# A change to a kernel

A Trainium2 kernel in Tile. Each change is traced through the code before it is run; then its result is given, and at the end why.

## The inputs

From the reference program:

~~~python
kernel_name = 'mk_adj_ffn_d2_adj_256_47e885'
~~~

The reference program's inputs, by name, type and shape:

~~~text
x: float32 [4096, 256]
adj: float32 [4096, 4096]
L0_gnn_gcn_w: float32 [256, 256]
L0_gnn_gcn_b: float32 [256]
L0_gnn_ln_g: float32 [256]
L0_gnn_ln_b: float32 [256]
L0_gnn_w_in: float32 [256, 1024]
L0_gnn_conv_w: float32 [512, 4]
L0_gnn_conv_b: float32 [512]
L0_gnn_w_xp: float32 [512, 48]
L0_gnn_w_dt: float32 [16, 512]
L0_gnn_b_dt: float32 [512]
L0_gnn_A_log: float32 [512, 16]
L0_gnn_D_skip: float32 [512]
L0_gnn_w_out: float32 [512, 256]
L0_ffn_gate_w: float32 [256, 8]
L0_ffn_gate_b: float32 [8]
L0_ffn_W1: float32 [8, 256, 512]
L0_ffn_b1: float32 [8, 512]
L0_ffn_W2: float32 [8, 512, 256]
L0_ffn_b2: float32 [8, 256]
L1_gnn_W_proj: float32 [256, 256]
L1_gnn_b_proj: float32 [256]
L1_gnn_W_gcn: float32 [256, 256]
L1_gnn_b_gcn: float32 [256]
L1_ffn_router_w1: float32 [256, 128]
L1_ffn_router_b1: float32 [128]
L1_ffn_router_w2: float32 [128, 6]
L1_ffn_router_b2: float32 [6]
L1_ffn_expert_w1: float32 [6, 256, 256]
L1_ffn_expert_b1: float32 [6, 256]
L1_ffn_expert_w2: float32 [6, 256, 256]
L1_ffn_expert_b2: float32 [6, 256]
L1_ffn_expert_w3: float32 [6, 256, 256]
L1_ffn_expert_b3: float32 [6, 256]
~~~

## The kernel

This version passes the check below. Parts that the changes do not touch are left out, as marked.

~~~python
from contextlib import ExitStack
import concourse.bass as bass
import concourse.tile as tile
from concourse import mybir
from concourse.bass import ds
from concourse.masks import make_identity, make_upper_triangular
from concourse._compat import with_exitstack
F32 = mybir.dt.float32
BF16 = mybir.dt.bfloat16
I32 = mybir.dt.int32
AF = mybir.ActivationFunctionType
ALU = mybir.AluOpType
AX = mybir.AxisListType
PSUM = bass.MemoryType.PSUM
DRAM = bass.MemoryType.DRAM
P = 128
CW = 512
TPC = CW // P
TR = 256
EPS = 1e-5
TOPK = 700
@with_exitstack
def kernel_body(ctx: ExitStack, tc: tile.TileContext, out: bass.AP, **a):
    nc = tc.nc
    x, adj, adjT = a["x"], a["adj"], a["adjT"]
    N, D = x.shape
    DB = D // P
    NT = N // P
    NC = N // CW
    DI = a["L0_gnn_w_out"].shape[0]
    MB = DI // P
    NS = a["L0_gnn_A_log"].shape[2]
    R = a["L0_gnn_w_dt"].shape[0]
    KC = a["L0_gnn_conv_w"].shape[2]
    E0 = a["L0_ffn_gate_w"].shape[2]
    HB = a["L0_ffn_b1"].shape[2]
    E1 = a["L1_ffn_router_w2"].shape[1]
    def tokens(ap, c):
        return ap[c * CW:(c + 1) * CW, :].rearrange("(t p) d -> p t d", p=P)
    const = ctx.enter_context(tc.tile_pool(name="const", bufs=1))
    small = ctx.enter_context(tc.tile_pool(name="small", bufs=3))
    dram = ctx.enter_context(tc.tile_pool(name="dram", bufs=1, space=DRAM))
    ident = const.tile([P, P], F32, name="ident")
    make_identity(nc, ident)
    mhalf = const.tile([P, 8], F32, name="mhalf")
    nc.gpsimd.memset(mhalf, -0.5)
    cmax = const.tile([1, NC], F32, name="cmax")
    x1d = [dram.tile([CW, D], F32, name=f"x1d{c}") for c in range(NC)]
    def load(pool, src, name, eng=None):
        t = pool.tile(list(src.shape), F32, name=name)
        (eng or nc.sync).dma_start(t, src)
        return t
    def load_bcast(pool, vec, name):
        t = pool.tile([P, vec.shape[1]], F32, name=name)
        nc.sync.dma_start(t, vec.to_broadcast([P, vec.shape[1]]))
        return t
    def layernorm(src, dst):
        T = src.shape[1]
        st = small.tile([P, T, 6], F32, name="ln_st")
        mv = small.tile([P, T, 2], F32, name="ln_mv")
        rs = small.tile([P, T], F32, name="ln_rs")
# ... lines 62 to 71 left out
    def transpose_chunk(psum, tag, src, evac):
        for k in range(DB):
            ps = psum.tile([P, CW], F32, name="ps_tr", tag=tag)
            for t in range(TPC):
                nc.tensor.transpose(ps[:, t * P:(t + 1) * P], src[:, t, k * P:(k + 1) * P], ident)
            evac(k, ps)
    def router(ps, bias_b, E, rev, renorm, oh, wv):
        T = ps.shape[1]
        lg = small.tile([P, T, E], F32, name="rt_lg")
        nc.vector.tensor_tensor(lg, ps, bias_b.unsqueeze(1).to_broadcast([P, T, E]), ALU.add)
        sh = [P, T, E]
        red = small.tile([P, T, 6], F32, name="rt_red")
        def col(i):
            return red[:, :, i:i + 1]
        nc.vector.tensor_reduce(col(0), lg, AX.X, ALU.max)
        nc.vector.tensor_tensor(lg, lg, col(0).to_broadcast(sh), ALU.subtract)
# ... lines 88 to 90 left out
        p = small.tile(sh, F32, name="rt_p")
# ... lines 92 to 94 left out
        for i in range(2):
# ... lines 96 to 101 left out
            if i == 0:
                q2 = small.tile(sh, F32, name="rt_q")
                nc.vector.scalar_tensor_tensor(q2, hots[0], -4.0, p, ALU.mult, ALU.add)
                q = q2
        if not renorm:
            nc.vector.tensor_copy(wv, red[:, :, 2:4])
        else:
# ... lines 109 to 113 left out
    def make_rev(pool, T, E, name):
        t = pool.tile([P, T, E], F32, name=name)
        for e in range(E):
            nc.gpsimd.memset(t[:, :, e:e + 1], float(E - e))
        return t
    def layer_T(psum, tag, xT, w, func, bias, dst, kb, mb):
        for m in range(mb):
            ps = psum.tile([P, CW], F32, name="ps_lt", tag=tag)
            for k in range(kb):
                nc.tensor.matmul(
                    ps, w[:, k, m * P:(m + 1) * P], xT[:, k, :], start=(k == 0), stop=(k == kb - 1)
                )
            nc.scalar.activation(dst[:, m, :], ps, func, bias=bias[:, m:m + 1])
    def after(later, earlier):
        tc.add_manual_dep(
            later.ins, earlier.ins.name,
            mybir.DependencyInfo(mybir.DependencyClass.Sync, mybir.DependencyReason.DATA),
            reason="rows written by several transfers",
        )
    class Dispatch:
        def __init__(self, pool, E, name, rb):
            self.E, self.pool, self.name, self.rb = E, pool, name, rb
            self.G = G = 2 * rb * TPC
            self.nb = nb = NC // rb
            self.K = 2 * N // TR + E - 1
            self.C = self.K * TR // P
            self.wv = pool.tile([P, NT, 2], F32, name=f"{name}_wv")
            self.hi = pool.tile([P, nb, G], F32, name=f"{name}_hi")
            self.lo = {}
            self.src = pool.tile([P, self.C], I32, name=f"{name}_src")
            self.dst = pool.tile([P, self.C], I32, name=f"{name}_dst")
            self.xd = dram.tile([N, D], F32, name=f"{name}_xd")
            self.ys = dram.tile([2 * N + self.K * TR, D], F32, name=f"{name}_ys")
            self.count = pool.tile([P, 1, E], F32, name=f"{name}_count")
# ... lines 148 to 150 left out
            for b in range(nb):
                t = pool.tile([P, G + 1, E], BF16, name=f"{name}_oh{b}")
# ... lines 153 to 155 left out
            self.group = pool.tile([P, nb, G], BF16, name=f"{name}_group")
# ... lines 157 to 163 left out
        def start(self):
            nc.gpsimd.memset(self.count, 0.0)
        def hots(self, b):
            return self.oh[b][:, :self.G, :].rearrange("p (t i) e -> p t i e", i=2)
        def place(self, b, psum, tag, pool):
            E, G = self.E, self.G
            oh = self.oh[b]
            ps = psum.tile([P, CW], F32, name="ps_pl", tag=tag)
            nc.tensor.matmul(
                ps[:, :(G + 1) * E], tri, oh.rearrange("p g e -> p (g e)"), start=True, stop=False
            )
            for g in range(G):
                nc.tensor.matmul(
                    ps[:, (g + 1) * E:(G + 1) * E], ones,
                    oh[:, g:g + 1, :].to_broadcast([P, G - g, E]),
                    start=False, stop=(g == G - 1),
                )
            at = small.tile([P, G + 1, E], F32, name="pl_at")
# ... lines 182 to 184 left out
            one = small.tile([P, G, E], F32, name="pl_one")
            row = small.tile([P, G], F32, name="pl_row")
            rowi = small.tile([P, G], I32, name="pl_rowi")
            loi = small.tile([P, G], I32, name="pl_loi")
            nc.vector.tensor_tensor(one, at[:, :G, :], oh[:, :G, :], ALU.mult)
            nc.vector.tensor_reduce(row, one, AX.X, ALU.add)
            nc.vector.tensor_copy(rowi, row)
            nc.vector.tensor_scalar(loi, rowi, P - 1, None, ALU.bitwise_and)
            nc.vector.tensor_scalar(rowi, rowi, P.bit_length() - 1, None, ALU.arith_shift_right)
            nc.vector.tensor_copy(row, loi)
            nc.vector.tensor_copy(self.hi[:, b, :], rowi)
            if b not in self.lo:
                self.lo[b] = pool.tile([P, G, P], BF16, name=f"{self.name}_lo{b}", bufs=1)
            nc.vector.tensor_tensor(
                self.lo[b], iota.unsqueeze(1).to_broadcast([P, G, P]),
                row.unsqueeze(2).to_broadcast([P, G, P]), ALU.is_equal,
            )
        def tables(self, psum, tp, biases):
            E, K, G, C, name = self.E, self.K, self.G, self.C, self.name
            nt = small.tile([P, E], F32, name="tb_nt", bufs=1)
            nti = small.tile([P, E], I32, name="tb_nti", bufs=1)
            ct = small.tile([P, 1, E], F32, name="tb_ct", bufs=1)
            base = small.tile([P, 1, E], F32, name="tb_base", bufs=1)
            nc.vector.tensor_scalar(nt, self.count[:, 0, :], float(TR - 1), None, ALU.add)
            nc.vector.tensor_copy(nti, nt)
            nc.vector.tensor_scalar(nti, nti, TR.bit_length() - 1, None, ALU.arith_shift_right)
            nc.vector.tensor_copy(nt, nti)
            nc.vector.tensor_tensor_scan(ct[:, 0, :], onesf[:, :E], nt, 0.0, ALU.mult, ALU.add)
            nc.vector.tensor_tensor(base[:, 0, :], ct[:, 0, :], nt, ALU.subtract)
            nc.vector.tensor_scalar(base, base, float(TR // P), None, ALU.mult)
            tmp = tp.tile([P, K, E], F32, name="tb_tmp", bufs=1)
            ge = tp.tile([P, K, E + 1], F32, name="tb_ge", bufs=1)
            ex = tp.tile([P, K], F32, name="tb_ex", bufs=1)
            self.exps = self.pool.tile([P, K], I32, name=f"{name}_exps")
            nc.vector.memset(ge[:, :, 0:1], 1.0)
            nc.vector.tensor_tensor(
                ge[:, :, 1:], iota[:, :K].unsqueeze(2).to_broadcast([P, K, E]),
                ct.to_broadcast([P, K, E]), ALU.is_ge,
            )
            nc.vector.tensor_reduce(ex, ge[:, :, 1:], AX.X, ALU.add)
            nc.vector.tensor_scalar(ex, ex, float(E - 1), None, ALU.min)
            nc.vector.tensor_copy(self.exps, ex)
            nc.vector.tensor_tensor(ge[:, :, :E], ge[:, :, :E], ge[:, :, 1:], ALU.subtract)
            ps = psum.tile([P, CW], F32, name="ps_inv", tag="pl")
            for b in range(self.nb):
                one = small.tile([P, G, E], F32, name="pl_one")
                shift = small.tile([P, G], F32, name="pl_row")
                eq = tp.tile([P, 2, G, C], BF16, name="tb_eq")
                hot = tp.tile([P, G, C], BF16, name="tb_hot")
                nc.vector.tensor_tensor(
                    one, self.oh[b][:, :G, :], base.to_broadcast([P, G, E]), ALU.mult
                )
                nc.vector.tensor_reduce(shift, one, AX.X, ALU.add)
                nc.vector.tensor_tensor(shift, shift, self.hi[:, b, :], ALU.add)
                nc.vector.tensor_tensor(
                    hot, iota[:, :C].unsqueeze(1).to_broadcast([P, G, C]),
                    shift.unsqueeze(2).to_broadcast([P, G, C]), ALU.is_equal,
                )
                nc.vector.tensor_scalar(eq[:, 0], hot, part1, None, ALU.mult)
                nc.vector.tensor_tensor(
# ... lines 245 to 252 left out
            inv = tp.tile([P, 2, C], F32, name="tb_inv", bufs=1)
            grp = tp.tile([P, C], I32, name="tb_grp", bufs=1)
            no = tp.tile([P, C], F32, name="tb_no", bufs=1)
            tok = tp.tile([P, C], F32, name="tb_tok", bufs=1)
# ... lines 257 to 264 left out
            for n, b in enumerate(biases):
                bk = self.pool.tile([P, b.shape[2], K], F32, name=f"{name}_b{n}")
                for m in range(b.shape[2]):
                    nc.vector.tensor_tensor(
                        tmp, ge[:, :, :E],
                        b[:, :, m].unsqueeze(1).to_broadcast([P, K, E]), ALU.mult,
                    )
                    nc.vector.tensor_reduce(bk[:, m, :], tmp, AX.X, ALU.add)
                out.append(bk)
            nc.vector.scalar_tensor_tensor(
                tok, inv[:, 1, :], float(P), inv[:, 0, :], ALU.mult, ALU.add
            )
            nc.vector.tensor_scalar(tok, tok, -1.0, None, ALU.add)
            nc.vector.tensor_scalar(no, inv[:, 0, :], 0.0, None, ALU.is_equal)
            nc.vector.tensor_scalar(inv[:, 1, :], iota[:, :C], float(P), part1, ALU.mult, ALU.add)
            nc.vector.tensor_scalar(inv[:, 1, :], inv[:, 1, :], float(2 * N), None, ALU.add)
            nc.vector.tensor_tensor(no, no, inv[:, 1, :], ALU.mult)
            nc.vector.tensor_tensor(tok, tok, no, ALU.add)
            nc.vector.tensor_copy(self.dst, tok)
            return out
        def fetch(self, k, xk):
            for j in range(TR // P):
                c = k * (TR // P) + j
                nc.gpsimd.indirect_dma_start(
                    out=xk[:, j, :], out_offset=None, in_=self.xd[:, :],
                    in_offset=bass.IndirectOffsetOnAxis(ap=self.src[:, c:c + 1], axis=0),
                )
        def put(self, k, yk):
            for j in range(TR // P):
                c = k * (TR // P) + j
                s_ = nc.gpsimd.indirect_dma_start(
                    out=self.ys[:, :],
                    out_offset=bass.IndirectOffsetOnAxis(ap=self.dst[:, c:c + 1], axis=0),
                    in_=yk[:, j, :], in_offset=None,
                )
                for o in self.sent[-3:]:
                    tc.declare_no_dep(s_.ins, o.ins, reason="distinct rows")
                if len(self.sent) > 3:
                    after(s_, self.sent[-4])
                self.sent.append(s_)
        def expert(self, k):
            return nc.values_load(
                self.exps[0:1, k:k + 1], engines=[mybir.EngineType.SP],
                min_val=0, max_val=self.E - 1,
                skip_runtime_bounds_check_because="clamped to the last expert",
            )
    class Route:
        def __init__(self, dp, psum, tags, pool, lo_pool, fm, source, logits, bias_b, renorm):
            self.dp, self.psum, self.tags, self.pool, self.lo_pool = dp, psum, tags, pool, lo_pool
            self.source, self.logits, self.bias_b, self.renorm = source, logits, bias_b, renorm
            self.ps = {}
            self.fm = fm
        def prepare(self, b):
            dp, E, T = self.dp, self.dp.E, self.dp.rb * TPC
            xn = self.pool.tile([P, T, D], F32, name="xn_r")
            layernorm(self.source[:, b * T:(b + 1) * T, :], xn)
            for i in range(dp.rb):
                xT = self.pool.tile([P, DB, CW], F32, name="xnT_r", tag="fm", bufs=self.fm)
                xi = xn[:, i * TPC:(i + 1) * TPC, :]
                nc.sync.dma_start(tokens(dp.xd, b * dp.rb + i), xi)
                transpose_chunk(
                    self.psum, self.tags[0], xi, lambda k, ps: nc.scalar.copy(xT[:, k, :], ps)
                )
                xT = self.logits(xT)
                if i == 0:
                    ps_l = self.psum.tile([P, CW], F32, name="ps_rt", tag=self.tags[1])
                w, kb = self.logits.w, self.logits.kb
                for t in range(TPC):
                    o = (i * TPC + t) * E
                    for k in range(kb):
                        nc.tensor.matmul(
                            ps_l[:, o:o + E], xT[:, k, t * P:(t + 1) * P], w[:, k, :],
                            start=(k == 0), stop=(k == kb - 1),
                        )
            self.ps[b] = ps_l
        def choose(self, b):
            dp, E, T = self.dp, self.dp.E, self.dp.rb * TPC
            router(
                self.ps.pop(b)[:, :T * E].rearrange("p (t e) -> p t e", e=E), self.bias_b, E,
                dp.rev, self.renorm, dp.hots(b), dp.wv[:, b * T:(b + 1) * T, :],
            )
            dp.place(b, self.psum, self.tags[2], self.lo_pool)
    class Logits:
        def __init__(self, w, kb, hidden=None):
            self.w, self.kb, self.hidden = w, kb, hidden
        def __call__(self, xT):
            return xT if self.hidden is None else self.hidden(xT)
    def expert_tiles(dp, psum, pool, weights, bias_out, layers, kb_out):
        ps_h, ps_o, ps_t = psum
        prev = None
        def finish(k, w, bk, hT):
            ps = ps_o.tile([P, 2, D], F32, name="ps_y")
            for j in range(2):
                for m in range(kb_out):
                    nc.tensor.matmul(
                        ps[:, j, :], hT[:, m, j * P:(j + 1) * P], w[:, m, :],
                        start=(m == 0), stop=(m == kb_out - 1),
                    )
            yk = pool.tile([P, 2, D], F32, name="yk", bufs=3)
            nc.vector.tensor_tensor(yk, ps, bk.unsqueeze(1).to_broadcast([P, 2, D]), ALU.add)
            dp.put(k, yk)
        def layer(w, xT, mb, func, bias, name):
            hT = pool.tile([P, mb, TR], F32, name=name)
            for mm in range(mb // 2):
                ps = ps_h.tile([P, 2, TR], F32, name="ps_h")
                for j in range(2):
                    m = 2 * mm + j
                    for d in range(DB):
                        nc.tensor.matmul(
                            ps[:, j, :], w[:, d, m * P:(m + 1) * P], xT[:, d, :],
                            start=(d == 0), stop=(d == DB - 1),
                        )
                    nc.scalar.activation(hT[:, m, :], ps[:, j, :], func, bias=bias[:, m])
            return hT
        for k in range(dp.K):
            e = dp.expert(k)
            xk = pool.tile([P, 2, D], F32, name="xk", bufs=4)
            dp.fetch(k, xk)
            ws = []
            for n, (src, shape) in enumerate(weights):
                w = pool.tile(shape, F32, name=f"wk{n}", bufs=3)
                nc.sync.dma_start(w, src(e))
                ws.append(w)
            bk = pool.tile([P, D], F32, name="bk", bufs=3)
            nc.sync.dma_start(bk, bias_out[ds(e, 1), :].to_broadcast([P, D]))
            ps = ps_t.tile([P, DB, TR], F32, name="ps_xt")
            for d in range(DB):
                for j in range(2):
                    nc.tensor.transpose(
                        ps[:, d, j * P:(j + 1) * P], xk[:, j, d * P:(d + 1) * P], ident
                    )
            hT = pool.tile([P, DB, TR], F32, name="xkT")
            nc.vector.tensor_copy(hT, ps)
            for n, (mb, func, bias) in enumerate(layers):
                hT = layer(ws[n], hT, mb, func, bias[:, :, k:k + 1], f"hk{n}")
                if n == 0 and prev is not None:
                    finish(*prev)
            prev = (k, ws[-1], bk, hT)
        finish(*prev)
    def combine(dp, pool, c, src, dst):
        yg = []
        for i in range(2):
            yg.append(pool.tile([P, TPC, D], F32, name="yg", bufs=3))
            ld = nc.sync.dma_start(yg[i], tokens(dp.ys, i * NC + c))
            for o in dp.sent[-4:]:
                after(ld, o)
        for t in range(TPC):
            s_ = c * TPC + t
            for i in range(2):
                nc.vector.scalar_tensor_tensor(
                    dst[:, s_, :], yg[i][:, t, :], dp.wv[:, s_, i:i + 1], (src, dst)[i][:, s_, :],
                    ALU.mult, ALU.add,
                )
    with ExitStack() as s1:
        wp = s1.enter_context(tc.tile_pool(name="w_gnn0", bufs=1))
        w1p = s1.enter_context(tc.tile_pool(name="work1", bufs=1))
        w2p = s1.enter_context(tc.tile_pool(name="work2", bufs=2))
        adp = s1.enter_context(tc.tile_pool(name="adj0", bufs=3))
        ps_pt = s1.enter_context(tc.tile_pool(name="ps_pt", bufs=1, space=PSUM))
        ps_y = s1.enter_context(tc.tile_pool(name="ps_y", bufs=2, space=PSUM))
        ps_a = s1.enter_context(tc.tile_pool(name="ps_a", bufs=2, space=PSUM))
        ps_m = s1.enter_context(tc.tile_pool(name="ps_m", bufs=3, space=PSUM))
        xl = wp.tile([P, NT, D], F32, name="xl")
        for c in range(NC):
            nc.sync.dma_start(xl[:, c * TPC:(c + 1) * TPC, :], tokens(x, c))
            sl = xl[:, c * TPC:(c + 1) * TPC, :]
            layernorm(sl, sl)
        gcn_w = load(wp, a["L0_gnn_gcn_w"], "gcn_w")
# ... lines 433 to 443 left out
        w_out = wp.tile([P, MB, D], F32, name="w_out")
# ... lines 445 to 447 left out
        carry = wp.tile([P, MB, KC - 1], F32, name="carry")
        state = wp.tile([P, MB, NS], F32, name="state")
        dD = wp.tile([P, MB, P], F32, name="dD")
# ... lines 451 to 454 left out
        H = MB // 2
        GS = NS // 2
        STEPS = H * 2 * GS
        W = R + 2 * NS
        HW = CW // 2
        PE_RATIO = 1.1
        FILL = {11: 8, 12: 2, 18: 3, 20: 2, 21: 6, 22: 1, 24: 40}
        PIECE, PE_STEP, DVE_STEP = 1.0, 2.0, 4.2
        PE_COST = {"gcn": 2, "turn": 0.8, "xz": 2, "project": 2, "dt": 1}
        DVE_COST = {"biased": 0.8, "stats": 1.4, "conv": 2.6, "soft": 2.7}
        psts, fronts = {}, {}
        def propagation(c):
            halves = psts[c] = []
            for r0 in range(c * CW, c * CW + CW, HW):
                pt = ps_pt.tile([P, DB, HW], F32, name="pt")
                for j4 in range(NT // 4):
                    at = adp.tile([P, 4, HW], F32, name="at")
# ... lines 472 to 485 left out
                pts = w1p.tile([P, DB, HW], F32, name="pts", bufs=2)
# ... lines 487 to 489 left out
        class Front:
            PLAN = {
# ... lines 492 to 500 left out
            EARLY = {
# ... lines 502 to 504 left out
            def __init__(self, c):
                self.c = c
                self.pts = psts.pop(c)
                self.h = w1p.tile([P, TPC, D], F32, name="h")
                self.st = small.tile([P, TPC, 6], F32, name="ln_st")
                self.mv = small.tile([P, TPC, 2], F32, name="ln_mv")
                self.rs = small.tile([P, TPC], F32, name="ln_rs")
                self.nm = small.tile([P, TPC], F32, name="ln_nm")
                self.ps, self.psy = {}, {}
            def at(self, i, plan=None):
                for name in (plan or self.PLAN).get(i, ()):
                    name, *arg = name.split()
                    getattr(self, "do_" + name)(*map(int, arg))
            def psum(self, key, shape=(P, CW)):
                self.ps[key] = ps_m.tile(list(shape), F32, name=f"ps_{key[0]}", tag="m")
                return self.ps[key]
            def do_gcn(self, hh):
                ps = self.psum(("gcn", hh), (P, 2, D))
                for j in range(2):
                    for k in range(DB):
                        nc.tensor.matmul(
                            ps[:, j, :], self.pts[hh][:, k, j * P:(j + 1) * P], gcn_w[:, k, :],
                            start=(k == 0), stop=(k == DB - 1),
                        )
            def do_biased(self, hh):
                hs = self.h[:, 2 * hh:2 * hh + 2, :]
                nc.vector.tensor_tensor(
                    hs, self.ps.pop(("gcn", hh)), gcn_b.unsqueeze(1).to_broadcast([P, 2, D]),
                    ALU.add,
                )
                nc.scalar.activation(hs, hs, AF.Relu)
            def do_stats(self, hh):
                for t in range(2 * hh, 2 * hh + 2):
                    nc.vector.bn_stats(self.st[:, t, :], self.h[:, t, :])
                    nc.vector.bn_aggr(self.mv[:, t, :], self.st[:, t, :])
            def do_root(self):
                nc.vector.tensor_scalar(self.rs, self.mv[:, :, 1], EPS, None, ALU.add)
                nc.gpsimd.tensor_tensor(self.rs, self.rs, mhalf[:, :TPC], ALU.pow)
            def do_normal(self):
                nc.vector.scalar_tensor_tensor(
                    self.nm, self.mv[:, :, 0], -1.0, self.rs, ALU.mult, ALU.mult
                )
                for t in range(TPC):
                    nc.scalar.activation(
                        self.h[:, t, :], self.h[:, t, :], AF.Identity, bias=self.nm[:, t:t + 1],
                        scale=self.rs[:, t:t + 1],
                    )
            def do_turn(self, k):
                ps = self.psum(("turn", k))
                for t in range(TPC):
                    nc.tensor.transpose(
                        ps[:, t * P:(t + 1) * P], self.h[:, t, k * P:(k + 1) * P], ident
                    )
            def do_turned(self, k):
                if k == 0:
                    self.hT = w1p.tile([P, DB, CW], F32, name="hT", tag="hl")
                nc.scalar.activation(
                    self.hT[:, k, :], self.ps.pop(("turn", k)), AF.Identity,
                    bias=ln_b[:, k:k + 1], scale=ln_g[:, k:k + 1],
                )
            def do_xz(self, m):
                if m == MB:
                    self.xc = w1p.tile([P, MB, KC - 1 + CW], F32, name="xc", tag="tmp")
                    self.us = w2p.tile([P, 2 * MB, CW], F32, name="us")
                    nc.scalar.copy(self.xc[:, :, :KC - 1], carry)
                ps = self.psum(("xz", m))
                for k in range(DB):
                    nc.tensor.matmul(
                        ps, w_in[:, k, m * P:(m + 1) * P], self.hT[:, k, :],
                        start=(k == 0), stop=(k == DB - 1),
                    )
            def do_in(self, m):
                ps = self.ps[("xz", m)]
                if m < MB:
                    nc.scalar.copy(self.xc[:, m, KC - 1:], ps)
                    nc.scalar.activation(
                        ps, self.xc[:, m, :CW], AF.Identity,
                        bias=conv_b[:, m:m + 1], scale=conv_w[:, m, 0:1],
                    )
                    if m == MB - 1:
                        nc.scalar.copy(carry, self.xc[:, :, CW:])
                else:
                    nc.scalar.copy(self.us[:, m, :], ps)
            def do_conv(self, m):
                ps = self.ps.pop(("xz", m))
                for k in range(1, KC):
                    nc.vector.scalar_tensor_tensor(
                        ps if k < KC - 1 else self.us[:, m, :], self.xc[:, m, k:k + CW],
                        conv_w[:, m, k:k + 1], ps, ALU.mult, ALU.add,
                    )
            def do_silu(self, i):
                part = self.us[:, MB:, :] if i == 2 else self.us[:, i * H:i * H + H, :]
                nc.scalar.activation(part, part, AF.Silu)
            def do_project(self, half):
                if half == 0:
                    self.psum(("dbc", 0))
                ps = self.ps[("dbc", 0)]
                for m in range(half * H, half * H + H):
                    nc.tensor.matmul(
                        ps[:W, :], w_xp[:, m, :], self.us[:, m, :],
                        start=(m == 0), stop=(m == MB - 1),
                    )
            def do_scatter(self):
                self.dbc = w1p.tile([W, CW], F32, name="dbc")
                nc.scalar.copy(self.dbc, self.ps.pop(("dbc", 0))[:W, :])
                self.bcd = dram.tile([2 * NS, CW], F32, name=f"bcd{self.c}")
                nc.sync.dma_start(self.bcd, self.dbc[R:W, :])
            def do_dt(self, m):
                if m == 0:
                    self.dt = [w2p.tile([P, H, CW], F32, name="dt", bufs=3) for _ in range(2)]
                    self.du = [w2p.tile([P, H, CW], F32, name="du", bufs=3) for _ in range(2)]
                    self.t1 = w1p.tile([P, 2, H, CW], F32, name="t1", tag="tmp")
                    self.lg = w1p.tile([P, 2, H, CW], F32, name="lg", tag="hl")
                nc.tensor.matmul(
                    self.psum(("dt", m)), w_dt[:, m * P:(m + 1) * P], self.dbc[:R, :],
                    start=True, stop=True,
                )
            def do_abs(self, m):
                ps = self.ps.pop(("dt", m))
                a, b = divmod(m, H)
                nc.scalar.activation(self.du[a][:, b, :], ps, AF.Abs, bias=b_dt[:, m:m + 1])
                nc.scalar.activation(self.dt[a][:, b, :], ps, AF.Relu, bias=b_dt[:, m:m + 1])
            def do_exp(self):
                for a in range(2):
                    nc.scalar.activation(self.du[a], self.du[a], AF.Exp, scale=-1.0)
            def do_plus(self):
                for a in range(2):
                    nc.scalar.activation(self.t1[:, a], self.du[a], AF.Identity, bias=1.0)
            def do_log(self):
                for a in range(2):
                    nc.scalar.activation(self.lg[:, a], self.du[a], AF.Ln, bias=1.0)
# ... lines 636 to 652 left out
        def keep_gated(c):
            yd = dram.tile([P, MB, CW], F32, name=f"yd{c}")
            nc.sync.dma_start(yd, fronts[c].us[:, :MB, :])
            return yd
        class Tail:
            def __init__(self, c, hh, kept=None):
                self.c, self.hh, self.kept = c, hh, kept
                self.xr = None
                self.todo = [lambda: self.product(0), lambda: self.product(1), self.put]
            @staticmethod
            def step(tails):
                if tails:
                    tails[0].todo.pop(0)()
                    if len(tails) > 1 and tails[1].xr is None:
                        tails[1].fetch()
                    if not tails[0].todo:
                        tails.pop(0)
            def fetch(self):
                self.xr = w2p.tile([P, 2, D], F32, name="xr")
                rows = tokens(x, self.c)[:, 2 * self.hh:2 * self.hh + 2, :]
                nc.sync.dma_start(self.xr, rows)
                if self.kept is None:
                    self.y = fronts[self.c].us[:, :MB, self.hh * HW:(self.hh + 1) * HW]
                else:
                    self.y = adp.tile([P, 4, HW], F32, name="at")
                    nc.sync.dma_start(self.y, self.kept[:, :, self.hh * HW:(self.hh + 1) * HW])
            def product(self, j):
                if self.xr is None:
                    self.fetch()
                if j == 0:
                    self.ps = ps_m.tile([P, 2, D], F32, name="ps_out", tag="m")
                for m in range(MB):
                    nc.tensor.matmul(
                        self.ps[:, j, :], self.y[:, m, j * P:(j + 1) * P], w_out[:, m, :],
                        start=(m == 0), stop=False,
                    )
                nc.tensor.matmul(self.ps[:, j, :], ident, self.xr[:, j, :], start=False, stop=True)
            def put(self):
                nc.scalar.copy(self.xr, self.ps)
                rows = tokens(x1d[self.c], 0)[:, 2 * self.hh:2 * self.hh + 2, :]
                nc.sync.dma_start(rows, self.xr)
        class Step:
            def __init__(self, c, i):
                self.c, self.i = c, i
                self.half, r = divmod(i, 2 * GS)
                self.g, self.mi = divmod(r, 2)
                self.m = 2 * self.half + self.mi
                self.f = fronts[c]
                self.diagonal = c >= NC - 2
            def inputs(self, prev):
                if self.mi == 0:
                    self.bb = w2p.tile([P, 2, CW], F32, name="bb")
                    self.cb = w2p.tile([P, 2, CW], F32, name="cb")
                    for t, r0 in ((self.bb, 2 * self.g), (self.cb, NS + 2 * self.g)):
                        nc.sync.dma_start(t, self.f.bcd[r0:r0 + 2, :].partition_broadcast(P))
                else:
                    self.bb, self.cb = prev.bb, prev.cb
                self.db = w2p.tile([P, 2, CW], F32, name="db")
                nc.gpsimd.tensor_tensor(
# ... lines 712 to 714 left out
            def decay(self, j):
                n = 2 * self.g + j
                da = ps_a.tile([P, CW], F32, name="da")
                nc.scalar.activation(
                    da, self.f.dt[self.half][:, self.mi, :], AF.Exp, scale=negA[:, self.m, n:n + 1]
                )
                return da
            def scan(self, j, da):
                n = 2 * self.g + j
                nc.vector.tensor_tensor_scan(
                    self.db[:, j, :], da, self.db[:, j, :], state[:, self.m, n:n + 1],
                    ALU.mult, ALU.add,
                )
            def product(self):
                nc.scalar.copy(
                    state[:, self.m, 2 * self.g:2 * self.g + 2], self.db[:, :, CW - 1]
                )
                self.hc = w2p.tile([P, 2, CW], F32, name="hc", bufs=6)
                nc.vector.tensor_tensor(self.hc, self.db, self.cb, ALU.mult)
            def total(self):
                f, m = self.f, self.m
                if self.g == 0:
                    f.psy[m] = ps_y.tile([P, CW], F32, name="psy")
                    if self.diagonal:
                        nc.tensor.matmul(
                            f.psy[m], dD[:, m, :], f.us[:, m, :], start=True, stop=False
                        )
                for j in range(2):
                    n = 2 * self.g + j
                    nc.tensor.matmul(
                        f.psy[m], ident, self.hc[:, j, :],
                        start=(n == 0 and not self.diagonal), stop=(n == NS - 1),
                    )
            def gate(self):
                f, m = self.f, self.m
                if self.g == GS - 1:
                    ps, u = f.psy.pop(m), f.us[:, m, :]
                    if not self.diagonal:
                        nc.vector.scalar_tensor_tensor(
                            ps, u, d_skip[:, m:m + 1], ps, ALU.mult, ALU.add
                        )
                    nc.vector.tensor_tensor(u, ps, f.us[:, MB + m, :], ALU.mult)
        with tc.manual_schedule(engines={
            mybir.EngineType.PE, mybir.EngineType.DVE, mybir.EngineType.Activation,
            mybir.EngineType.Pool,
        }):
# ... lines 761 to 772 left out
            def advance(k=1):
                for _ in range(k):
                    next(prop, None)
# ... lines 776 to 790 left out
            for n in range(NC * STEPS):
# ... lines 792 to 804 left out
                if i == 8:
                    fr = Front(c + 1) if c + 1 < NC else None
                    prop = propagation(c + 2) if c + 2 < NC else iter(())
                if i == STEPS - 1 and fr is not None:
                    fr.at(i, Front.EARLY)
                nxt = Step(*divmod(n + 1, STEPS)) if n + 1 < NC * STEPS else None
                if nxt is not None:
                    nxt.inputs(cur)
                old, das = das, []
                for j in range(2):
                    cur.scan(j, old[j])
                    if nxt is not None:
                        das.append(nxt.decay(j))
                if 7 < i < STEPS - 1 and fr is not None:
                    fr.at(i, Front.EARLY)
                cur.product()
# ... lines 821 to 824 left out
                if i in (7, 23):
                    advance()
                if i > 7 and fr is not None:
                    fr.at(i)
                Tail.step(tails)
# ... lines 830 to 840 left out
    keep = ctx.enter_context(tc.tile_pool(name="keep", bufs=1))
    x2 = keep.tile([P, NT, D], F32, name="x2")
    gn = keep.tile([P, NT, D], F32, name="gn")
    b_gcn = load(keep, a["L1_gnn_b_gcn"], "b_gcn")
    b_gcn_b = load_bcast(keep, a["L1_gnn_b_gcn_row"], "b_gcn_b")
    onesf = keep.tile([P, P], F32, name="onesf")
    nc.gpsimd.memset(onesf, 1.0)
    ones = keep.tile([P, P], BF16, name="ones_b")
    nc.gpsimd.memset(ones, 1.0)
    tri = keep.tile([P, P], BF16, name="tri")
    make_upper_triangular(nc, tri, 1.0, diag=False)
    iota = keep.tile([P, P], F32, name="iota")
    nc.vector.tensor_tensor_scan(iota, onesf, onesf, -1.0, ALU.mult, ALU.add)
    part1 = keep.tile([P, 1], F32, name="part1")
    nc.vector.tensor_reduce(part1, tri, AX.X, ALU.add)
    nc.vector.tensor_scalar(part1, part1, -1.0, float(P), ALU.mult, ALU.add)
    wp = ctx.enter_context(tc.tile_pool(name="w_ffn0", bufs=1))
    with ExitStack() as s2:
# ... lines 859 to 862 left out
        b1 = load(wp, a["L0_ffn_b1"], "b1")
        dp = Dispatch(wp, E0, "d0", 2)
        w_proj = load(wp, a["L1_gnn_W_proj"], "w_proj")
        b_proj = load(wp, a["L1_gnn_b_proj"], "b_proj")
        w_gcn = load(wp, a["L1_gnn_W_gcn"], "w_gcn")
        with ExitStack() as st:
            tp = st.enter_context(tc.tile_pool(name="tiles0", bufs=2))
            with ExitStack() as sr:
                rp = sr.enter_context(tc.tile_pool(name="route0", bufs=2))
                ps_r = sr.enter_context(tc.tile_pool(name="ps_r0", bufs=2, space=PSUM))
                rt = Route(
                    dp, ps_r, ("tr", "rt", "pl"), rp, rp, 2, x2, Logits(gate_w, DB), gate_b, False
                )
                rt.prepare(0)
                for b in range(dp.nb):
                    if b + 1 < dp.nb:
                        rt.prepare(b + 1)
                    rt.choose(b)
                (b1k,) = dp.tables(ps_r, rp, [b1])
            expert_tiles(
                dp,
                [st.enter_context(tc.tile_pool(name=n, bufs=f, space=PSUM))
                 for n, f in (("ps_h0", 3), ("ps_o0", 2), ("ps_t0", 2))],
                tp,
                [
                    (lambda e: a["L0_ffn_W1"][ds(e, 1)].rearrange("o (k p) h -> p (o k) h", p=P),
                     [P, DB, HB * P]),
                    (lambda e: a["L0_ffn_W2"][ds(e, 1)].rearrange("o (k p) d -> p (o k) d", p=P),
                     [P, HB, D]),
                ],
                a["L0_ffn_b2"], [(HB, AF.Gelu, b1k)], HB,
            )
        keep1 = ctx.enter_context(tc.tile_pool(name="keep1", bufs=1))
        x3 = keep1.tile([P, NT, D], F32, name="x3")
        rw1 = load(keep1, a["L1_ffn_router_w1"], "rw1")
        rb1 = load(keep1, a["L1_ffn_router_b1"], "rb1")
        rw2 = load(keep1, a["L1_ffn_router_w2"].rearrange("p (k e) -> p k e", k=1), "rw2")
        rb2 = load_bcast(keep1, a["L1_ffn_router_b2"], "rb2")
        eb1 = load(keep1, a["L1_ffn_expert_b1"], "eb1")
        eb2 = load(keep1, a["L1_ffn_expert_b2"], "eb2")
        dp1 = Dispatch(keep1, E1, "d1", 1)
        def route1(pool, psum, tags, fm):
            def hidden(xT):
                rh = pool.tile([P, 1, CW], F32, name="rh", bufs=1)
                layer_T(psum, tags[0], xT, rw1, AF.Relu, rb1, rh, DB, 1)
                return rh
            return Route(
                dp1, psum, tags, pool, keep1, fm, x3, Logits(rw2, 1, hidden), rb2, True
            )
        adp = s2.enter_context(tc.tile_pool(name="adj1", bufs=4))
        wk = s2.enter_context(tc.tile_pool(name="work_g1", bufs=2))
        ps_f = s2.enter_context(tc.tile_pool(name="ps_f", bufs=2, space=PSUM))
        ps_m = s2.enter_context(tc.tile_pool(name="ps_m1", bufs=4, space=PSUM))
        def node_features(c):
            xn = wk.tile([P, TPC, D], F32, name="xn", tag="xn_r")
            layernorm(x2[:, c * TPC:(c + 1) * TPC, :], xn)
            xT = wk.tile([P, DB, CW], F32, name="xnT2", tag="fm", bufs=4)
            transpose_chunk(ps_m, "m", xn, lambda k, ps: nc.scalar.copy(xT[:, k, :], ps))
            h2 = wk.tile([P, DB, CW], F32, name="h2", tag="fm", bufs=4)
            layer_T(ps_m, "m", xT, w_proj, AF.Tanh, b_proj, h2, DB, DB)
            for hh in range(TPC // 2):
                ps = ps_m.tile([P, 2, D], F32, name="ps_gn", tag="m")
# ... lines 925 to 933 left out
        def propagate1(c, before):
            pf = ps_f.tile([P, DB, CW], F32, name="pf")
            cnt = wk.tile([P, 2, CW], BF16, name="cnt", bufs=1)
            for j2 in range(NT // 2):
                before(j2)
                at = adp.tile([P, 2, CW], F32, name="at1")
                f = adp.tile([P, 2, CW], F32, name="f1")
# ... lines 941 to 960 left out
            pc = ps_m.tile([P, CW], F32, name="pc", tag="m")
# ... lines 962 to 964 left out
            fT = wk.tile([P, DB, CW], F32, name="fT", tag="fm", bufs=4)
            for k in range(DB):
                nc.scalar.activation(fT[:, k, :], pf[:, k, :], AF.Relu, bias=b_gcn[:, k:k + 1])
            for hh in range(TPC // 2):
                ps = ps_m.tile([P, 2, D], F32, name="ps_ft", tag="m")
# ... lines 970 to 977 left out
        def features_of(j2):
            if j2 % (TPC // 2) == 0:
                c = j2 // (TPC // 2)
                combine(dp, wk, c, x2, x2)
                node_features(c)
        early = route1(wk, ps_m, ("m", "m", "m"), 4)
        def route_of(c):
            def step(j2):
                if j2 == 2:
                    early.prepare(c)
                elif j2 == 6:
                    early.choose(c)
            return step
        for c in range(NC):
            propagate1(c, route_of(c - 1) if c > 0 else features_of)
    most = small.tile([1, 1], F32, name="most", bufs=1)
    mosti = small.tile([1, 1], I32, name="mosti", bufs=1)
    nc.vector.tensor_reduce(most, cmax, AX.X, ALU.max)
    nc.vector.tensor_copy(mosti, most)
    many = nc.values_load(mosti[0:1, 0:1], min_val=0, max_val=N)
    with ExitStack() as s3:
        gp = s3.enter_context(tc.tile_pool(name="topk", bufs=1))
        ps_t = s3.enter_context(tc.tile_pool(name="ps_t", bufs=2, space=PSUM))
        ps_m = s3.enter_context(tc.tile_pool(name="ps_m2", bufs=1, space=PSUM))
        with tc.If(many > TOPK):
            with tc.For_i(0, NT, 1) as i:
                f = gp.tile([P, N], F32, name="f_all")
# ... lines 1005 to 1008 left out
                one = gp.tile([P, N], BF16, name="one_all")
                nc.gpsimd.memset(one, 1.0)
                eq = gp.tile([P, N], BF16, name="eq")
                pre = gp.tile([P, N], F32, name="pre")
                th = gp.tile([P, 1], I32, name="th")
                cand = gp.tile([P, 1], I32, name="cand")
                ge = gp.tile([P, 1], I32, name="ge")
                cnt = gp.tile([P, 1], F32, name="cnt")
# ... lines 1017 to 1035 left out
                pr = ps_m.tile([P, D], F32, name="ps_row")
                for j4 in range(NT // 4):
                    ps = ps_t.tile([P, 4, P], F32, name="ps_ta")
                    fT = gp.tile([P, 4, P], F32, name="fT_all", bufs=2)
# ... lines 1040 to 1048 left out
                row = gp.tile([P, D], F32, name="row")
                xrow = gp.tile([P, D], F32, name="xrow")
                nc.sync.dma_start(xrow, x2[:, ds(i, 1), :].rearrange("p o d -> p (o d)"))
                nc.vector.tensor_tensor(row, pr, b_gcn_b, ALU.add)
                nc.vector.tensor_scalar(row, row, 0.0, None, ALU.max)
                nc.vector.tensor_tensor(row, row, xrow, ALU.add)
                nc.sync.dma_start(x3[:, ds(i, 1), :].rearrange("p o d -> p (o d)"), row)
            dp1.start()
            again = route1(gp, ps_t, ("ps_ta", "ps_ta", "ps_ta"), 1)
            for c in range(NC - 1):
                again.prepare(c)
                again.choose(c)
    with ExitStack() as s4:
        with ExitStack() as st:
            tp = st.enter_context(tc.tile_pool(name="tiles1", bufs=2))
            with ExitStack() as sr:
                rp = sr.enter_context(tc.tile_pool(name="route1", bufs=2))
                ps_r = sr.enter_context(tc.tile_pool(name="ps_r1", bufs=2, space=PSUM))
                rt = route1(rp, ps_r, ("tr", "rt", "pl"), 1)
                rt.prepare(NC - 1)
                rt.choose(NC - 1)
                b1k, b2k = dp1.tables(ps_r, rp, [eb1, eb2])
            expert_tiles(
                dp1,
                [st.enter_context(tc.tile_pool(name=n, bufs=f, space=PSUM))
                 for n, f in (("ps_h1", 3), ("ps_o1", 2), ("ps_t1", 2))],
                tp,
                [
                    (lambda e, i=i: a[f"L1_ffn_expert_w{i}"][:, ds(e, 1)].rearrange(
                        "p o k h -> p (o k) h"), [P, DB, D])
                    for i in (1, 2, 3)
                ],
                a["L1_ffn_expert_b3"], [(DB, AF.Relu, b1k), (DB, AF.Relu, b2k)], DB,
            )
        op = s4.enter_context(tc.tile_pool(name="out1", bufs=2))
        for c in range(NC):
            combine(dp1, op, c, x3, x3)
            nc.sync.dma_start(tokens(out, c), x3[:, c * TPC:(c + 1) * TPC, :])
def _lay_out(inputs):
    import numpy as np
    g = {k: np.asarray(v) for k, v in inputs.items()}
    def col(v):
        return v.reshape(-1, P).T
    def rows(w):
        return w.reshape(-1, P, w.shape[-1]).transpose(1, 0, 2)
    def cols3(b):
        return b.reshape(b.shape[0], -1, P).transpose(2, 0, 1)
    def rows4(w):
        return w.reshape(w.shape[0], -1, P, w.shape[-1]).transpose(2, 0, 1, 3)
    r = {"x": g["x"], "adj": g["adj"], "adjT": g["adj"].T}
    for n in ("gcn_w", "w_in", "w_xp", "conv_w", "A_log"):
        r["L0_gnn_" + n] = rows(g["L0_gnn_" + n])
    for n in ("ln_g", "ln_b", "conv_b", "b_dt", "D_skip"):
        r["L0_gnn_" + n] = col(g["L0_gnn_" + n])
    r["L0_gnn_gcn_b"] = g["L0_gnn_gcn_b"].reshape(1, -1)
    for n in ("w_dt", "w_out"):
        r["L0_gnn_" + n] = g["L0_gnn_" + n]
    r["L0_ffn_gate_w"] = rows(g["L0_ffn_gate_w"])
    r["L0_ffn_gate_b"] = g["L0_ffn_gate_b"].reshape(1, -1)
    r["L0_ffn_b1"] = cols3(g["L0_ffn_b1"])
    for n in ("W1", "W2", "b2"):
        r["L0_ffn_" + n] = g["L0_ffn_" + n]
# ... lines 1111 to 1121 left out
    for n in ("expert_b1", "expert_b2"):
        r["L1_ffn_" + n] = cols3(g["L1_ffn_" + n])
    r["L1_ffn_expert_b3"] = g["L1_ffn_expert_b3"]
    return {k: np.ascontiguousarray(v) for k, v in r.items()}
def kernel(**inputs):
    import concourse.bacc as _bacc
    from concourse.bass_utils import run_bass_kernel_spmd as _run
    laid = _lay_out(inputs)
    nc = _bacc.Bacc("TRN2", target_bir_lowering=False, num_devices=1)
    arrays, args = {}, {}
    for name, v in laid.items():
        arrays[f"in_{name}_dram"] = v
        args[name] = nc.dram_tensor(
            f"in_{name}_dram", v.shape, mybir.dt.from_np(v.dtype), kind="ExternalInput"
        ).ap()
    out = nc.dram_tensor("out_0_dram", laid["x"].shape, F32, kind="ExternalOutput").ap()
    with tile.TileContext(nc) as tc:
        kernel_body(tc, out, **args)
    r = _run(nc, [arrays], core_ids=[0])
    return r.results[0]["out_0_dram"]
~~~

## The check

Each version is built for the chip and then run in the instruction-level simulator with its race detector on. The run must end, and the outputs must be finite and agree with the reference within bounds. A version can fail by a data race, a semaphore race, a deadlock, NaN or inf, wrong values, a read of memory that it has not written, or a refusal by the build. The simulator fills memory that was never written with NaN and refuses most reads of bytes that still belong to an earlier tile. Tile gives a tile its slot at its first write; tiles of one tag take their slots in the order in which the code first writes them, while other ready work may be reordered; a deadlock over slots is found when the kernel is built.

## Change 1, to the kernel above

~~~diff
--- before.py
+++ after.py
@@ -295,7 +295,7 @@
                 s_ = nc.gpsimd.indirect_dma_start(
                     out=self.ys[:, :],
                     out_offset=bass.IndirectOffsetOnAxis(ap=self.dst[:, c:c + 1], axis=0),
-                    in_=yk[:, j, :], in_offset=None,
+                    in_=yk[:, j, :], in_offset=None, compute_op=ALU.add,
                 )
                 for o in self.sent[-3:]:
                     tc.declare_no_dep(s_.ins, o.ins, reason="distinct rows")
~~~

### Trace

1. The diff has one hunk, in `Dispatch.put`. The scatter `nc.gpsimd.indirect_dma_start(out=self.ys[:, :], ...)` gains `compute_op=ALU.add`. It touches the DRAM tile `{name}_ys` as destination, the SBUF tile `yk` as source and the index tile `dst`. No pool tag, PSUM bank, shape or index value is altered. Both dispatchers, `d0` and `d1`, go through it.

2. Legality: is an accumulating indirect DMA allowed on this queue? The Trainium skill's page "DMA: Bandwidth & Descriptors" ties per-element accumulate to the software generator on GpSimd, and the call is `nc.gpsimd`. Source `yk[:, j, :]` is F32 and `ys` is F32, so there is no cast. Offsets run along axis 0 with one I32 per partition, 128 rows per call. Nothing printed makes the operand illegal; this closes.

3. Semantics: before, each call overwrote 128 rows of `ys`. Now each call reads those rows, adds `yk`, and writes the sum. The destination has become an input, so the bytes under it need a value before the first scatter.

4. Who writes `ys` before then? It is created by `self.ys = dram.tile([2 * N + self.K * TR, D], F32, name=f"{name}_ys")`. The printed uses are the scatter in `put` and the load `tokens(dp.ys, i * NC + c)` in `combine`. `start` only does `nc.gpsimd.memset(self.count, 0.0)`. `tables` prints its work on `inv`, `tok`, `dst` and `exps`, and no write to `ys`. Parts of `__init__` and `tables` are left out; a clearing write of `ys` is not shown. The overwriting scatter needed none, by step 5.

5. Are all loaded rows covered by the scatter? For a used slot `tok = inv[:,1]*128 + inv[:,0] - 1`, a row below 2N. For an empty slot `no` is 1, `inv[:,0]` is 0, and the row becomes `2N + 128*c + p`, distinct per slot. `combine` loads rows `(i*NC + c)*CW` up to 2N in total. Each token's two choices occupy two used slots, so every loaded row is named once. The plain scatter thus defined every loaded row by itself.

6. First trip: `k = 0`, `j = 0`, `c = 0`. 128 rows of `d0_ys` are read for the add. No printed line wrote them, and the simulator fills such memory with NaN. NaN plus a finite `yk` is NaN, written back. At `j = 1` another 128 distinct rows meet the same fate. A middle trip, and the last `k = K - 1`, name fresh rows again, so no row receives a defined value from an earlier trip.

7. Could repeated rows matter, with one addend lost? Used rows are unique by token and choice, and empty-slot rows are unique by `c` and `p`. The skill's warning on repeated indices in one accumulating DMA does not bite.

8. Race question: `for o in self.sent[-3:]: tc.declare_no_dep(...)` lets four scatters be in flight, and the skill warns that an accumulate beside another access of the same bytes loses writes. Call 4 waits on call 0 through `after(s_, self.sent[-4])`; calls 1 to 3 remain unordered with it. Their rows differ, so the bytes touched differ. A detector that judged the whole `self.ys[:, :]` would already see overlapping plain writes; judged by rows, the read side adds no overlap. The remaining risk is small.

9. Wait question: could the new read side close a cycle? The edges point from a later scatter to an earlier one on the same queue, and `yk` has `bufs=3`, unaltered. Even a conservative dependency would only point backwards. No cycle follows.

10. Downstream: `combine(dp, wk, c, x2, x2)` loads `yg` and runs `scalar_tensor_tensor(dst, yg, wv, ...)` with mult and add. NaN in `yg` makes `x2` NaN, which then flows through layernorm and on to `x3` and `out`.

11. Weighing: the certain fault on every schedule is the add onto undefined `ys` rows, at the first scatter of `d0`. It may be reported as a read of unwritten memory, yet the fill being NaN makes a non-finite value the natural first sign. A race is only possible and ranks below. A pass would require an unseen clearing of `ys`. The forecast is failure through NaN.

Verdict before the run: it produces NaN or inf (chance of passing: 5 in 100).

### Result

The version produced NaN or inf.

~~~text
NonfiniteError: d0_ys_7057 has 131072 nan elements, 100%
~~~

## Trying a fix

Step 6 found it: `d0_ys` is added onto while undefined. With `D` likely 256, 131072 elements are 512 rows, one `combine` load, 100% NaN. A repair must zero all of `ys` before any scatter; `expert_tiles` serves both dispatchers and offers a `yk` slot.

~~~diff
--- before.py
+++ after.py
@@ -302,4 +302,6 @@
                 if len(self.sent) > 3:
                     after(s_, self.sent[-4])
+                else:
+                    after(s_, self.zeroed)
                 self.sent.append(s_)
         def expert(self, k):
@@ -352,4 +354,10 @@
     def expert_tiles(dp, psum, pool, weights, bias_out, layers, kb_out):
         ps_h, ps_o, ps_t = psum
+        zero = pool.tile([P, 2, D], F32, name="yk", bufs=3)
+        nc.gpsimd.memset(zero, 0.0)
+        dp.zeroed = nc.sync.dma_start(
+            dp.ys[:, :].rearrange("(t p) d -> p t d", p=P),
+            zero[:, 0:1, :].to_broadcast([P, 2 * NT + dp.C, D]),
+        )
         prev = None
         def finish(k, w, bk, hT):
~~~

One transfer writes zero once to each of the `2 * NT + dp.C` blocks of 128 rows, so every add starts from zero. The first four scatters wait for it explicitly, and later ones through `self.sent[-4]`. The zeros borrow a `yk` slot, adding no SBUF. Risks are the repeated SBUF source being refused, or the detector objecting to accumulating scatters that overlap in flight; both seem less likely than a pass. Chance of passing: 80 in 100.

The patched version passed the check.

The run confirms that the accumulating scatters pass once `ys` starts from zero; the patched version was not run on a chip. This cures the fault and keeps the add. The first four scatters now wait for the clearing transfer. The blocks past row 2N are cleared too, though `combine` never loads them, so "must zero all of `ys`" asks for more than the outputs need: each loaded row has to be zero before its add. No run left out the added `else` edges, so their need is not shown. The patch in `expert_tiles` covers both dispatchers.

## Why change 1 failed

The deciding rule is that an accumulating DMA reads its destination before it writes it, as the Trainium skill's page "DMA: Bandwidth & Descriptors" says; the check adds that unwritten memory holds NaN. Before the change the plain scatter overwrote each used row, so `ys` needed no initial value. On a chip, whatever those rows of DRAM held before would be added to the results, so harm is expected (not run).

The trace in hindsight. The forecast was right. Steps 4 and 6 decided it, and both hold: no initial write of `ys`, then an add onto the NaN fill.

Recounted: at call 4, `self.sent[-4]` is call 0; an empty slot gives 2N + 128c + p, since `part1` is p + 1. Both agree with the trace.

Step 11 rightly places the fault at the first scatter; if `D` is 256, the reported size is that of one later load in `combine`, where the NaN was noticed. Step 4 leaned on partly hidden `__init__` and `tables`; the result settles that nothing cleared the reported rows. Step 5's single coverage also rests on left-out lines.

The race doubt of step 8 is answered as far as the simulator goes: the patched version keeps the accumulate and the `declare_no_dep` lines, and the race detector raised nothing.

To carry over. When a DMA write into a DRAM tile becomes an accumulate, find, for each destination row that is used later, the line that gives it its starting value before the first add to it, because the destination is now also read.
